# A change to a kernel

A Trainium2 kernel in raw Bass. Each change is traced through the code before it is run; then its result is given, and at the end why.

## The inputs

From the reference program:

~~~python
kernel_name = 'mk_vit_tower_cls_d1_tok_img768_r4_37ea9d'
~~~

The reference program's inputs, by name, type and shape:

~~~text
x: float32 [8, 3, 128, 128]
cls_tok: float32 [1, 1, 192]
L0_tok_patch_w: float32 [192, 3, 16, 16]
L0_tok_patch_b: float32 [192]
L0_tok_ln_g: float32 [192]
L0_tok_ln_b: float32 [192]
L0_tok_qkv_w: float32 [192, 576]
L0_tok_qkv_b: float32 [576]
L0_tok_proj_w: float32 [192, 192]
L0_tok_proj_b: float32 [192]
L0_tok_ff1_w: float32 [192, 768]
L0_tok_ff1_b: float32 [768]
L0_tok_ff2_w: float32 [768, 192]
L0_tok_ff2_b: float32 [192]
L0_attn_qkv_w: float32 [576, 192]
L0_attn_proj_w: float32 [192, 192]
L0_attn_proj_b: float32 [192]
L0_attn_rand_matrix: float32 [12, 16, 32]
L0_ffn_norm1_w: float32 [192]
L0_ffn_norm1_b: float32 [192]
L0_ffn_qkv_w: float32 [576, 192]
L0_ffn_qkv_b: float32 [576]
L0_ffn_proj_w: float32 [192, 192]
L0_ffn_proj_b: float32 [192]
L0_ffn_norm2_w: float32 [192]
L0_ffn_norm2_b: float32 [192]
L0_ffn_w_gate: float32 [192, 8]
L0_ffn_W1: float32 [8, 192, 768]
L0_ffn_b1: float32 [8, 768]
L0_ffn_W2: float32 [8, 768, 192]
L0_ffn_b2: float32 [8, 192]
~~~

## The kernel

This version passes the check below. Parts that the changes do not touch are left out, as marked.

~~~python
from contextlib import ExitStack
import numpy as np
import concourse.bass as bass
from concourse import mybir
F32 = mybir.dt.float32
F32R = mybir.dt.float32r
ALU = mybir.AluOpType
ACT = mybir.ActivationFunctionType
AXX = mybir.AxisListType.X
IMAGES = 8
PATCHES = 64
TOKENS = PATCHES + 1
D = 192
CH = 96
KC = D // CH
HEADS = 12
HD = D // HEADS
PAD = 32
HPC = 128 // PAD
HC = HEADS // HPC
HIDDEN = 768
FC = HIDDEN // 128
EXPERTS = 8
GROUPS = 2
GI = IMAGES // GROUPS
ALL = IMAGES * TOKENS
NG = GI * TOKENS
GATE_ROWS = 104
GATE_TILES = ALL // GATE_ROWS
EPS = 1e-5
DENOM_EPS = 1e-12
FEATURES = 2 * HD
SCALE = float(HD) ** -0.5
COLS96 = ["patch_b", "tok_ln_g", "tok_ln_b", "tok_ff2_b", "tok_proj_b", "perf_proj_b",
          "n1_w", "n1_b", "ffn_proj_b", "n2_w", "n2_b", "cls"]
COLS128 = [("tok_ff1_b", FC), ("tok_q_b", HC), ("tok_k_b", HC), ("tok_v_b", HC),
           ("ffn_q_b", HC), ("ffn_k_b", HC), ("ffn_v_b", HC), ("b1", EXPERTS * FC),
           ("feat_add", 1), ("feat_mul", 1)]
def build_tower(nc, dram, out):
    ctx = ExitStack()
    with ctx:
        def sem(name):
            return ctx.enter_context(nc.semaphore(name))
# ... lines 44 to 48 left out
        def place(name, shape, at, dt=F32):
            return nc.alloc_sbuf_tensor_at(name, shape, dt, offset=at)
        def own(name, shape, dt=F32):
# ... lines 52 to 58 stand in the diff
        mean_w = own("mean_w", [CH, CH])
        cols96 = own("cols96", [CH, 2 * len(COLS96)])
        cols128 = own("cols128", [128, sum(w for _, w in COLS128)])
        w_gate = own("w_gate", [CH, KC, EXPERTS])
        b2 = own("b2", [EXPERTS, D])
        proj_b_eff = own("proj_b_eff", [CH, 2, KC])
        eps_col = own("eps_col", [CH, 1])
# ... lines 66 to 75 left out
        x2 = own("x2", [CH, KC, ALL])
        xp = own("xp", [CH, KC, ALL])
        nrm = own("nrm", [CH, KC, ALL])
        at_xc = reserve(4 * KC * ALL)
        at_sq = reserve(4 * KC * ALL)
        at_z = reserve(4 * KC * ALL)
        xc = place("xc", [CH, KC, ALL], at_xc)
# ... lines 83 to 88 stand in the diff
        x1 = xp
        at_s1 = reserve(4 * (2 * KC * HIDDEN + 2 * FC * D))
# ... lines 91 to 99 left out
        wv = {"tok": tok_place("tok_wv", [CH, KC, D])}
        wo = {"tok": tok_place("tok_wo", [128, HC, D])}
        for blk in ("perf", "ffn"):
# ... lines 103 to 107 left out
        at_u = reserve(4 * 4 * FC * ALL)
        patches = place("patches", [128, FC, IMAGES * PATCHES], at_u + 4 * FC * ALL)
        patch_w = place("patch_w", [128, FC, D], at_u + 4 * 2 * FC * ALL)
        hid = place("hid", [128, FC, IMAGES * PATCHES], at_u)
        kbd = place("kbd", [128, HC, HPC, ALL], at_u + 4 * FC * ALL)
        qT = place("qT", [128, HC, ALL], at_u + 4 * 3 * FC * ALL)
        oT = place("oT", [128, HC, ALL], at_u + 4 * 3 * FC * ALL + 4 * HC * ALL)
        prob = place("prob", [TOKENS, HEADS, TOKENS], at_u)
        eprob = place("eprob", [TOKENS, HEADS, TOKENS], at_u + 3136)
        probT = place("probT", [TOKENS, HEADS, TOKENS], at_u + 6272)
# ... lines 118 to 125 stand in the diff
        rowmax = own("rowmax", [TOKENS, HEADS])
        den = own("den", [128, HC, TOKENS])
        rden = own("rden", [128, HC, TOKENS])
        lden = own("lden", [128, HC, TOKENS])
        kfeat = own("kfeat", [TOKENS, HC * 128])
        kvbd = own("kvbd", [128, HC, 128])
        w1f = own("w1f", [CH, KC, HIDDEN])
        w2f = own("w2f", [128, FC, D])
        n1, n2 = 4 * KC * HIDDEN, 4 * FC * D
        at_s = [reserve(2 * n1 + 2 * n2), at_s1]
        w1h = [place(f"w1h{s}", [CH, KC, HIDDEN], at_s[s], F32R) for s in range(2)]
        w1l = [place(f"w1l{s}", [CH, KC, HIDDEN], at_s[s] + n1, F32R) for s in range(2)]
# ... lines 138 to 145 stand in the diff
        xl = own("xl", [CH, KC, ALL], F32R)
        logit = own("logit", [GATE_ROWS, GATE_TILES, EXPERTS])
        cmp_gt = own("cmp_gt", [GATE_ROWS, GATE_TILES, EXPERTS, EXPERTS])
        cmp_eq = own("cmp_eq", [GATE_ROWS, GATE_TILES, EXPERTS, EXPERTS])
        rank = own("rank", [GATE_ROWS, GATE_TILES * EXPERTS])
        gsum = own("gsum", [GATE_ROWS, GATE_TILES])
# ... lines 152 to 166 stand in the diff
        id0_ready = sem("id0_ready")
        consts_set = sem("consts_set")
# ... lines 169 to 171 left out
        ln_var = sem("ln_var")
# ... lines 173 to 178 stand in the diff
        ff2_ready = sem("ff2_ready")
# ... lines 180 to 185 left out
        q_copied = sem("q_copied")
        x_copied = sem("x_copied")
        s_ready = sem("s_ready")
        max_ready = sem("max_ready")
        sub_done = sem("sub_done")
        exp_done = sem("exp_done")
        pt_ready = sem("pt_ready")
        pt_taken = sem("pt_taken")
        v_ready = sem("v_ready")
        v_taken = sem("v_taken")
        o_ready = sem("o_ready")
        den_ready = sem("den_ready")
        den_log = sem("den_log")
        rden_ready = sem("rden_ready")
        o_done = sem("o_done")
# ... lines 201 to 203 left out
        proj_taken = sem("proj_taken")
# ... lines 205 to 211 left out
        kv_ready = sem("kv_ready")
        kv_taken = sem("kv_taken")
        clamp_done = sem("clamp_done")
        perf_vready = sem("perf_vready")
        perf_vtaken = sem("perf_vtaken")
        perf_oready = sem("perf_oready")
        perf_den = sem("perf_den")
        perf_rden = sem("perf_rden")
        perf_odone = sem("perf_odone")
        xh_ready = sem("xh_ready")
        xl_ready = sem("xl_ready")
        gl_ready = sem("gl_ready")
        gchain = sem("gchain")
        gexp = sem("gexp")
        gt_ready = sem("gt_ready")
        gt_taken = sem("gt_taken")
# ... lines 228 to 235 left out
        e1_ready = sem("e1_ready")
        e1_gelu = sem("e1_gelu")
        gated = sem("gated")
        h_hi = sem("h_hi")
        h_lo = sem("h_lo")
        y_ready = sem("y_ready")
        base_ready = sem("base_ready")
        out_ready = sem("out_ready")
        stored = sem("stored")
        block = ctx.enter_context(nc.Block())
        def cols(g, tokens):
            return slice(g * GI * tokens, (g + 1) * GI * tokens)
        MEAN, VAR, PT0, VB, OB = (4, 5), (6, 7), 3, 5, 6
# ... lines 249 to 254 stand in the diff
                    sp.dma_start(w1f[:], dram["w1"][0]).then_inc(w1_loaded, 16)
                    sp.dma_start(w2f[:], dram["w2"][0]).then_inc(w2_loaded, 16)
            sp.wait_ge(gt_taken, 2)
            sp.dma_start(gates_dram, gates_T[:]).then_inc(g_stored, 16)
            sp.wait_ge(g_stored, 16)
            sp.dma_start(gate_b[0][:], gates_dram[0:1, :].partition_broadcast(128)).then_inc(g_loaded[0], 16)
            def next_expert(u, s, row):
                sp.wait_ge(w1_lo, u)
                sp.dma_start(w1f[:], row(dram["w1"])).then_inc(w1_loaded, 16)
                sp.wait_ge(w2_lo, u)
                sp.dma_start(w2f[:], row(dram["w2"])).then_inc(w2_loaded, 16)
# ... lines 266 to 268 left out
            sp.dma_start(gate_b[1][:], gates_dram[1:2, :].partition_broadcast(128)).then_inc(g_loaded[1], 16)
            next_expert(1, 1, lambda w: w[1])
            with sp.Fori(0, (EXPERTS - 2) // 2) as i:
                for s in range(2):
                    u = 2 * i + (2 + s)
                    sp.wait_ge(gated, FC * (u - 1))
                    next_gates(u, s)
                    next_expert(u, s, lambda w: w[bass.ds(u, 1)].rearrange("o p k n -> (o p) k n"))
            for g in range(GROUPS):
                sp.wait_ge(out_ready, g + 1)
                sp.dma_start(out[:, :, cols(g, TOKENS)], outbuf[:, :, cols(g, TOKENS)]).then_inc(stored, 16)
            sp.wait_ge(stored, 16 * GROUPS)
        @block.gpsimd
        def _(pool):
# ... lines 283 to 297 left out
            def lo2(s, u):
                pool.wait_ge(w2_hi, u + 1)
                nc.gpsimd.tensor_tensor(w2l[s][:], w2f[:], w2h[s][:].bitcast(F32), ALU.subtract).then_inc(w2_lo, 1)
# ... lines 301 to 303 left out
            pool.wait_ge(f_done, 2 * GROUPS * HC)
# ... lines 305 to 310 stand in the diff
                lo2(s, u)
            iteration(0, 0)
# ... lines 313 to 317 left out
        def _(act):
            def layernorm(n, T):
                for g in range(GROUPS):
                    c = cols(g, T)
                    act.wait_ge(ln_xc, GROUPS * n + g + 1)
                    if n:
                        act.wait_ge(ln_var, GROUPS * n)
                    nc.scalar.activation(sq[:, :, c], xc[:, :, c], ACT.Square).then_inc(ln_sq, 1)
                for g in range(GROUPS):
                    c = cols(g, T)
                    v = GROUPS * n + g + 1
                    act.wait_ge(ln_var, v)
                    nc.scalar.activation(rstd[:, c], ps[0:CH, VAR[g], 0:GI * T], ACT.Ln,
# ... lines 331 to 343 stand in the diff
                        t = (f * GROUPS + g) * FC + m
                        act.wait_ge(ff1_ready, t + 1)
                        nc.scalar.activation(hid[:, m, cols(g, PATCHES)], ps[:, t % 4, 0:GI * PATCHES],
                                             ACT.Gelu_apprx_tanh, bias=col("tok_ff1_b", m)).then_inc(ff1_gelu, 1)
# ... lines 348 to 354 left out
            def attention(a, T):
                def exp(b):
                    n = IMAGES * a + b
                    act.wait_ge(sub_done, n + 1)
                    act.wait_ge(pt_ready, n)
                    nc.scalar.activation(eprob[0:T, :, 0:T], prob[0:T, :, 0:T], ACT.Exp,
                                         scale=SCALE).then_inc(exp_done, 1)
                def take_v(b):
                    n = IMAGES * a + b
                    act.wait_ge(v_ready, n + 1)
                    nc.scalar.copy(vpad[0:T, :, 0:HD],
                                   ps[0:T, VB, 0:D].rearrange("p (h d) -> p h d", d=HD)).then_inc(v_taken, 1)
                def take_pt(b):
                    n = IMAGES * a + b
                    act.wait_ge(pt_ready, n + 1)
                    half = HEADS // 2
                    for j in range(2):
                        last = nc.scalar.copy(
                            probT[0:T, half * j:half * (j + 1), 0:T],
                            ps[0:T, PT0 + j, 0:half * T].rearrange("p (h t) -> p h t", t=T))
                    last.then_inc(pt_taken, 1)
                def reciprocal(b):
                    n = IMAGES * a + b
                    act.wait_ge(den_ready, n + 1)
                    nc.scalar.activation(lden[:, :, 0:T], den[:, :, 0:T], ACT.Ln).then_inc(den_log, 1)
                    act.wait_ge(den_log, n + 1)
                    nc.scalar.activation(rden[:, :, 0:T], lden[:, :, 0:T], ACT.Exp,
# ... lines 382 to 393 stand in the diff
            exp_and_log()
            act.wait_ge(loaded["cols96"], 16)
            for g in range(GROUPS):
                for m in range(KC):
                    act.wait_ge(patch_ready, 2 * g + m + 1)
                    last = nc.scalar.activation(tokx[:, m, cols(g, PATCHES)],
                                                ps[0:CH, 2 * g + m, 0:GI * PATCHES], ACT.Identity,
                                                bias=vec("patch_b", m))
# ... lines 402 to 414 left out
            for g in range(GROUPS):
                for c in range(2 * HC):
# ... lines 417 to 420 left out
                    nc.scalar.activation(flin[:, t % 2, :], ps[:, t % 4, 0:NG], ACT.Identity,
                                         scale=col("feat_mul", 0), bias=col("feat_add", 0)).then_inc(f_lin, 1)
            for g in range(GROUPS):
                for c in range(HC):
                    t = HC * g + c
# ... lines 426 to 431 stand in the diff
                act.wait_ge(perf_vready, b + 1)
# ... lines 433 to 447 stand in the diff
                act.wait_ge(w1_loaded, 16 * (u + 1))
                nc.scalar.copy(w1h[s][:], w1f[:]).then_inc(w1_hi, 1)
# ... lines 450 to 475 stand in the diff
                for g in range(GROUPS):
                    c, v = cols(g, T), GROUPS * n + g + 1
                    wait_src(g)
                    dve.wait_ge(ln_mean, v)
                    mean = ps[0:CH, MEAN[g], 0:GI * T].unsqueeze(1).to_broadcast([CH, KC, GI * T])
                    nc.vector.tensor_tensor(xc[:, :, c], src[:, :, c], mean, ALU.subtract).then_inc(ln_xc, 1)
                for g in range(GROUPS):
                    c, v = cols(g, T), GROUPS * n + g + 1
                    dve.wait_ge(ln_rstd, v)
                    dve.wait_ge(ln_xc, v)
                    r = rstd[:, c].unsqueeze(1).to_broadcast([CH, KC, GI * T])
                    nc.vector.tensor_tensor((dst or z)[:, :, c], xc[:, :, c], r, ALU.mult).then_inc(ln_z, 1)
            def take_k(a, T, bias):
                for g in range(GROUPS):
                    for c in range(HC):
                        t = (a * GROUPS + g) * HC + c
                        dve.wait_ge(k_ready, t + 1)
                        nc.vector.scalar_tensor_tensor(
                            kbd[:, c, :, cols(g, T)],
                            ps[:, 2 + t % 2, 0:GI * T].unsqueeze(1).to_broadcast([128, HPC, GI * T]),
                            col(bias, c),
                            headmask[:].unsqueeze(2).to_broadcast([128, HPC, GI * T]),
# ... lines 498 to 505 stand in the diff
                                            AXX, ALU.max).then_inc(max_ready, 1)
                    dve.wait_ge(max_ready, n + 1)
                    dve.wait_ge(exp_done, n)
                    m = rowmax[0:T, :].rearrange("p (c h) -> p c h", c=HC).unsqueeze(3).to_broadcast(
                        [T, HC, HPC, T])
# ... lines 511 to 530 stand in the diff
                        dve.wait_ge(proj_ready, 4 * p + 2 * g + m + 1)
                        fn(m, cols(g, T), ps[0:CH, 4 + 2 * g + m, 0:GI * T]).then_inc(proj_taken, 1)
            def proj_bias(i, name):
                dve.wait_ge(pbe_ready, i + 1)
                nc.vector.tensor_tensor(proj_b_eff[:, i, :], ps[0:CH, 7, 0:KC], vec(name),
                                        ALU.add).then_inc(pbe_done, 1)
# ... lines 537 to 542 stand in the diff
                last = nc.vector.tensor_scalar(pos_b[:, c, :], pos[:, c, :], vec("tok_ln_b", c), None, ALU.add)
            last.then_inc(posb_ready, 1)
            layernorm(0, PATCHES, tokx, lambda g: dve.wait_ge(tokx_ready, g + 1))
            dve.wait_ge(posb_ready, 1)
            for g in range(GROUPS):
                c = cols(g, PATCHES)
                dve.wait_ge(ln_z, g + 1)
# ... lines 550 to 576 left out
            layernorm(1, TOKENS, h, lambda g: dve.wait_ge(ff2_taken, 4 + 2 * (g + 1)), nrm)
            for g in range(GROUPS):
                for c in range(2 * HC):
                    t = 2 * HC * g + c
                    dve.wait_ge(f_lin, t + 1)
# ... lines 582 to 622 stand in the diff
                ins.then_inc(gchain, 1)
                dve.wait_ge(gchain, steps[0])
# ... lines 625 to 631 stand in the diff
            step(nc.vector.tensor_tensor(cmp_eq[:], other, own_e, ALU.is_equal))
            step(nc.vector.tensor_tensor(cmp_eq[:], cmp_eq[:],
# ... lines 634 to 645 left out
            step(nc.vector.tensor_tensor(gates[:], gates[:],
# ... lines 647 to 663 stand in the diff
                iteration(2 * i + 1, 1, i)
# ... lines 665 to 674 left out
        def _(pe):
            def product(dst, pairs):
                for i, (lhsT, rhs) in enumerate(pairs):
                    last = nc.tensor.matmul(dst, lhsT, rhs, start=i == 0, stop=i == len(pairs) - 1)
                return last
            def layernorm(n, T, src, wait_src):
                for g in range(GROUPS):
                    wait_src(g)
                    product(ps[0:CH, MEAN[g], 0:GI * T],
                            [(mean_w[:], src[:, k, cols(g, T)]) for k in range(KC)]).then_inc(ln_mean, 1)
                for g in range(GROUPS):
                    pe.wait_ge(ln_sq, GROUPS * n + g + 1)
                    product(ps[0:CH, VAR[g], 0:GI * T],
                            [(mean_w[:], sq[:, k, cols(g, T)]) for k in range(KC)]).then_inc(ln_var, 1)
# ... lines 689 to 721 left out
            def values(b, k, T, blk, bank, taken, before, done):
                pe.wait_ge(x_copied, IMAGES * k + b + 1)
                if not (isinstance(b, int) and before + b == 0):
                    pe.wait_ge(taken, before + b)
# ... lines 726 to 776 stand in the diff
                    for m in range(KC):
                        product(ps[0:CH, 4 + 2 * g + m, 0:GI * T],
                                [(wo[blk][:, c, m * CH:(m + 1) * CH], oT[:, c, cols(g, T)])
                                 for c in range(HC)]).then_inc(proj_ready, 1)
# ... lines 781 to 792 stand in the diff
            feed_forward(0, id0, lambda g: pe.wait_ge(id0_ready, g + 1))
            have("tok_wq", "tok_wk", "tok_wv", "tok_wo", "ident", "cols128")
            queries_keys(0, "tok", PATCHES, ffo, lambda g: pe.wait_ge(ff2_taken, 2 * (g + 1)))
            value_bias("tok", "tok_v_b")
            attention(0, 0, PATCHES, "tok")
            project("tok", PATCHES, lambda g: pe.wait_ge(o_done, GI * (g + 1)))
            feed_forward(1, x1, lambda g: pe.wait_ge(proj_taken, 2 * (g + 1)))
# ... lines 800 to 856 left out
            keys_values(IMAGES - 1)
# ... lines 858 to 887 stand in the diff
                    pe.wait_ge(e1_gelu, t - 1)
# ... lines 889 to 896 left out
                last.then_inc(e1_ready, 1)
            def second_layer(u, s, m, last_expert=False):
                pe.wait_ge(h_lo, FC * u + m + 1)
                for g in range(GROUPS):
                    c = cols(g, TOKENS)
                    for o in range(KC):
# ... lines 903 to 911 stand in the diff
                pe.wait_ge(w1_lo, u + 1)
                for m in range(FC):
                    first_layer(u, s, m)
                    if m == 0:
                        pe.wait_ge(w2_lo, u)
                    second_layer(u - 1, 1 - s, m)
            pe.wait_ge(xl_ready, GROUPS)
# ... lines 919 to 924 stand in the diff
            iteration(EXPERTS - 1, 1)
            pe.wait_ge(w2_lo, EXPERTS)
            for m in range(FC):
                second_layer(EXPERTS - 1, 1, m, last_expert=True)
# ... lines 929 to 936 left out
def layout(a):
# ... lines 938 to 959 left out
    for blk, w, p in (("tok", a["L0_tok_qkv_w"], a["L0_tok_proj_w"]),
                      ("perf", a["L0_attn_qkv_w"].T, a["L0_attn_proj_w"].T),
                      ("ffn", a["L0_ffn_qkv_w"].T, a["L0_ffn_proj_w"].T)):
# ... lines 963 to 987 left out
    for blk, bias in (("tok", a["L0_tok_qkv_b"]), ("ffn", a["L0_ffn_qkv_b"])):
        for i, n in enumerate("qkv"):
            v128[f"{blk}_{n}_b"] = pad_vec(bias[i * D:(i + 1) * D])
    o["cols128"] = np.concatenate([v128[n] for n, _ in COLS128], axis=1)
# ... lines 992 to 998 stand in the diff
    o["mean_w"] = np.full((CH, CH), 1.0 / D, np.float32)
    return {k: np.ascontiguousarray(v, dtype=np.float32) for k, v in o.items()}
def kernel(**inputs):
# ... lines 1002 to 1004 left out
    arrays, dram = {}, {}
    for name, v in layout({k: np.asarray(v) for k, v in inputs.items()}).items():
        arrays[f"in_{name}"] = v
        dram[name] = nc.dram_tensor(f"in_{name}", v.shape, F32, kind="ExternalInput").ap()
# ... lines 1009 to 1012 left out
~~~

## The check

Each version is built for the chip and then run in the instruction-level simulator with its race detector on. The run must end, and the outputs must be finite and agree with the reference within bounds. A version can fail by a data race, a semaphore race, a deadlock, NaN or inf, wrong values, a read of memory that it has not written, or a refusal by the build. The simulator fills memory that was never written with NaN and refuses most reads of bytes that still belong to an earlier tile.

## Change 1, to the kernel above

~~~diff
--- before.py
+++ after.py
@@ -52,7 +52,6 @@
             return place(name, shape, reserve(4 * int(np.prod(shape[1:]))), dt)
         ident = own("ident", [128, 128])
         headmask = own("headmask", [128, HPC])
-        blockmask = own("blockmask", [128, 128])
         earlier = own("earlier", [128, EXPERTS, EXPERTS])
         pos = own("pos", [CH, KC, PATCHES])
         pos_b = own("pos_b", [CH, KC, PATCHES])
@@ -83,6 +82,7 @@
         sq = place("sq", [CH, KC, ALL], at_sq)
         z = place("z", [CH, KC, ALL], at_z)
         rstd = own("rstd", [CH, ALL])
+        rstd2 = place("rstd2", [CH, ALL], at_sq)
         tokx = place("tokx", [CH, KC, IMAGES * PATCHES], at_z)
         id0 = x2
         ffo = nrm
@@ -118,8 +118,9 @@
         fq = place("fq", [128, HC, ALL], at_u + 4 * FC * ALL)
         fk = place("fk", [128, HC, ALL], at_u + 4 * FC * ALL + 4 * HC * ALL)
         flin = place("flin", [128, 2, NG], at_u + 4 * FC * ALL + 8 * HC * ALL)
-        hh = [place(f"hh{s}", [128, FC, ALL], at_u + 4 * s * FC * ALL, F32R) for s in range(2)]
-        hl = [place(f"hl{s}", [128, FC, ALL], at_u + 4 * (2 + s) * FC * ALL, F32R) for s in range(2)]
+        hg = place("hg", [128, FC, ALL], at_u)
+        hh = place("hh", [128, FC, ALL], at_u + 4 * FC * ALL, F32R)
+        hl = place("hl", [128, FC, ALL], at_u + 4 * 2 * FC * ALL, F32R)
         q_img = own("q_img", [128, HC, TOKENS])
         x_img = own("x_img", [CH, KC, TOKENS])
         vpad = own("vpad", [TOKENS, HEADS, PAD])
@@ -138,8 +139,7 @@
         w2h = [place(f"w2h{s}", [128, FC, D], at_s[s] + 2 * n1, F32R) for s in range(2)]
         w2l = [place(f"w2l{s}", [128, FC, D], at_s[s] + 2 * n1 + n2, F32R) for s in range(2)]
         gate_b = [own(f"gate_b{s}", [128, ALL]) for s in range(2)]
-        hg = place("hg", [128, ALL], at_xc)
-        gh = place("gh", [128, ALL], at_xc + 4 * ALL)
+        gh = place("gh", [128, ALL], at_xc)
         gates_T = place("gates_T", [EXPERTS, ALL], at_sq)
         outbuf = z
         xh = own("xh", [CH, KC, ALL], F32R)
@@ -152,15 +152,17 @@
         gates = own("gates", [GATE_ROWS, GATE_TILES, EXPERTS])
         ps = ctx.enter_context(nc.psum_tensor("ps", [128, 8, 512], F32))
         gates_dram = nc.dram_tensor("gates_by_expert", [EXPERTS, ALL], F32, kind="Internal").ap()
-        loads = [("patches", patches), ("patch_w", patch_w), ("cols96", cols96), ("mean_w", mean_w),
+        PS = FC // 2
+        loads = [("cols96", cols96), ("mean_w", mean_w),
                  ("pos", pos), ("ff1_w", ff1_w), ("cols128", cols128), ("ff2_w", ff2_w),
                  ("tok_wq", wq["tok"]), ("tok_wk", wk["tok"]), ("headmask", headmask), ("ident", ident),
                  ("tok_wv", wv["tok"]), ("tok_wo", wo["tok"]),
                  ("perf_wq", wq["perf"]), ("perf_wk", wk["perf"]), ("rand_w", rand_w),
-                 ("perf_wv", wv["perf"]), ("blockmask", blockmask), ("perf_wo", wo["perf"]),
+                 ("perf_wv", wv["perf"]), ("perf_wo", wo["perf"]),
                  ("ffn_wq", wq["ffn"]), ("ffn_wk", wk["ffn"]), ("ffn_wv", wv["ffn"]),
                  ("ffn_wo", wo["ffn"]), ("w_gate", w_gate), ("earlier", earlier), ("b2", b2)]
         loaded = {name: sem(f"loaded_{name}") for name, _ in loads}
+        loaded |= {f"{name}{i}": sem(f"loaded_{name}{i}") for name in ("patch_w", "patches") for i in range(PS)}
         patch_ready = sem("patch_ready")
         tokx_ready = sem("tokx_ready")
         posb_ready = sem("posb_ready")
@@ -173,6 +175,11 @@
         ln_log = sem("ln_log")
         ln_rstd = sem("ln_rstd")
         ln_z = sem("ln_z")
+        twice_half = sem("twice_half")
+        twice_var = sem("twice_var")
+        twice_log = sem("twice_log")
+        twice_rstd = sem("twice_rstd")
+        twice_z = sem("twice_z")
         aff = sem("aff")
         ff1_ready = sem("ff1_ready")
         ff1_gelu = sem("ff1_gelu")
@@ -249,6 +256,10 @@
         KLB, PVB, KVB, POB = 0, 1, 2, 3
         @block.sync
         def _(sp):
+            for i in range(PS):
+                k = slice(2 * i, 2 * i + 2)
+                sp.dma_start(patch_w[:, k], dram["patch_w"][:, k]).then_inc(loaded[f"patch_w{i}"], 16)
+                sp.dma_start(patches[:, k], dram["patches"][:, k]).then_inc(loaded[f"patches{i}"], 16)
             for name, dst in loads:
                 sp.dma_start(dst[:], dram[name]).then_inc(loaded[name], 16)
                 if name == "tok_wo":
@@ -305,6 +316,11 @@
             copies(TOKENS, fk, nrm, kl_ready, perf_vready, 0)
             pool.wait_ge(q_taken, 2 * GROUPS * HC)
             copies(TOKENS, qT, nrm, s_ready, v_ready, IMAGES)
+            for g in range(GROUPS):
+                c = cols(g, TOKENS)
+                pool.wait_ge(xh_ready, g + 1)
+                nc.gpsimd.tensor_tensor(xl[:, :, c], nrm[:, :, c], xh[:, :, c].bitcast(F32),
+                                        ALU.subtract).then_inc(xl_ready, 1)
             def iteration(u, s, last=False):
                 if not last:
                     lo1(1 - s, u + 1)
@@ -331,13 +347,13 @@
                                          bias=eps_col[:, 0:1]).then_inc(ln_log, 1)
                     act.wait_ge(ln_log, v)
                     nc.scalar.activation(rstd[:, c], rstd[:, c], ACT.Exp, scale=-0.5).then_inc(ln_rstd, 1)
-            def affine(n, i, w, b):
-                for g in range(GROUPS):
-                    act.wait_ge(ln_z, GROUPS * n + g + 1)
+            def affine(ready, before, w, b, dst, done):
+                for g in range(GROUPS):
+                    act.wait_ge(ready, before + g + 1)
                     for c in range(KC):
-                        last = nc.scalar.activation(nrm[:, c, cols(g, TOKENS)], z[:, c, cols(g, TOKENS)],
+                        last = nc.scalar.activation(dst[:, c, cols(g, TOKENS)], z[:, c, cols(g, TOKENS)],
                                                     ACT.Identity, scale=vec(w, c), bias=vec(b, c))
-                    last.then_inc(aff, 1)
+                    last.then_inc(done, 1)
             def gelus(f):
                 for g in range(GROUPS):
                     for m in range(FC):
@@ -382,12 +398,12 @@
                                          scale=-1.0).then_inc(rden_ready, 1)
                 exp(0)
                 take_v(0)
-                with act.Fori(0, IMAGES - 1) as b:
+                take_pt(0)
+                with act.Fori(1, IMAGES) as b:
+                    exp(b)
+                    reciprocal(b - 1)
+                    take_v(b)
                     take_pt(b)
-                    exp(b + 1)
-                    reciprocal(b)
-                    take_v(b + 1)
-                take_pt(IMAGES - 1)
                 reciprocal(IMAGES - 1)
             def exp_and_log():
                 nc.scalar.preload_act_table_set("natural_log_exp_and_others")
@@ -426,6 +442,14 @@
                     act.wait_ge(qf_ready, t + 1)
                     nc.scalar.activation(qT[:, c, cols(g, TOKENS)], ps[:, 4 + t % 2, 0:NG],
                                          ACT.Exp).then_inc(qf_done, 1)
+            def take_kv(b):
+                act.wait_ge(kv_ready, b + 1)
+                for j in range(HPC):
+                    r = slice(PAD * j, PAD * (j + 1))
+                    last = nc.scalar.activation(
+                        kvbd[r, :, r], ps[r, KVB, 0:HC * 128].rearrange("p (c n) -> p c n", c=HC)[:, :, r],
+                        ACT.Copy, scale=1.0 / FEATURES)
+                last.then_inc(kv_taken, 1)
             def key_features(b):
                 act.wait_ge(kl_ready, b + 1)
                 nc.scalar.activation(kfeat[:], ps[0:TOKENS, KLB, 0:HC * 128], ACT.Exp).then_inc(kf_done, 1)
@@ -433,15 +457,24 @@
                 nc.scalar.copy(vpad[:, :, 0:HD],
                                ps[0:TOKENS, PVB, 0:D].rearrange("p (h d) -> p h d", d=HD)
                                ).then_inc(perf_vtaken, 1)
-            with act.Fori(0, IMAGES) as b:
-                key_features(b)
+            key_features(0)
+            with act.Fori(0, IMAGES - 1) as b:
+                take_kv(b)
+                key_features(b + 1)
+            take_kv(IMAGES - 1)
             layernorm(2, TOKENS)
-            layernorm(3, TOKENS)
-            affine(3, 0, "n1_w", "n1_b")
+            for g in range(GROUPS):
+                c = cols(g, TOKENS)
+                act.wait_ge(twice_var, g + 1)
+                nc.scalar.activation(rstd2[:, c], rstd2[:, c], ACT.Ln, bias=eps_col[:, 0:1]).then_inc(twice_log, 1)
+                act.wait_ge(twice_log, g + 1)
+                nc.scalar.activation(rstd2[:, c], rstd2[:, c], ACT.Exp, scale=-0.5).then_inc(twice_rstd, 1)
+            affine(twice_z, 0, "n1_w", "n1_b", nrm, aff)
             take_q(1, TOKENS, "ffn_q_b")
             attention(1, TOKENS)
-            layernorm(4, TOKENS)
-            affine(4, 1, "n2_w", "n2_b")
+            layernorm(3, TOKENS)
+            affine(ln_z, 3 * GROUPS, "n2_w", "n2_b", nrm, aff)
+            affine(ln_z, 3 * GROUPS, "n2_w", "n2_b", xh, xh_ready)
             act.wait_ge(gchain, 8)
             nc.scalar.activation(gates[:], logit[:], ACT.Exp).then_inc(gexp, 1)
             def hi1(s, u):
@@ -450,26 +483,33 @@
             def hi2(s, u):
                 act.wait_ge(w2_loaded, 16 * (u + 1))
                 nc.scalar.copy(w2h[s][:], w2f[:]).then_inc(w2_hi, 1)
-            def iteration(u, s, last=False):
+            def rounded(u, m):
+                t = FC * u + m
+                act.wait_ge(gated, t + 1)
+                nc.scalar.copy(hh[:, m, :], gh[:]).then_inc(h_hi, 1)
+            def gelu(u, m):
+                t = FC * u + m
+                act.wait_ge(e1_ready, t + 1)
+                p = 2 * (m % 2)
+                first = sum(w for _, w in COLS128[:7])
+                nc.scalar.activation(hg[:, m, :].rearrange("p (g t) -> p g t", g=GROUPS), ps[:, p:p + 2, 0:NG],
+                                     ACT.Gelu, bias=cols128[:, bass.ds(first + t, 1)]).then_inc(e1_gelu, 1)
+            def iteration(u, s, first=False, last=False):
                 for m in range(FC):
-                    t = FC * u + m
-                    act.wait_ge(e1_ready, t + 1)
-                    p = 2 * (m % 2)
-                    i = sum(w for _, w in COLS128[:7])
-                    act_b = cols128[:, bass.ds(i + t, 1)]
-                    nc.scalar.activation(hg[:].rearrange("p (g t) -> p g t", g=GROUPS), ps[:, p:p + 2, 0:NG],
-                                         ACT.Gelu, bias=act_b).then_inc(e1_gelu, 1)
-                    act.wait_ge(gated, t + 1)
-                    nc.scalar.copy(hh[s][:, m, :], gh[:]).then_inc(h_hi, 1)
+                    if not first:
+                        rounded(u - 1, m)
+                    gelu(u, m)
                     if m == 1 and not last:
                         hi1(1 - s, u + 1)
                     if m == 3:
                         hi2(s, u)
-            iteration(0, 0)
+            iteration(0, 0, first=True)
             with act.Fori(0, (EXPERTS - 2) // 2) as i:
                 iteration(2 * i + 1, 1)
                 iteration(2 * i + 2, 0)
             iteration(EXPERTS - 1, 1, last=True)
+            for m in range(FC):
+                rounded(EXPERTS - 1, m)
         @block.vector
         def _(dve):
             def layernorm(n, T, src, wait_src, dst=None):
@@ -498,8 +538,8 @@
                             ALU.add, ALU.mult).then_inc(k_taken, 1)
             shuffle = [HD + i % HD for i in range(PAD)]
             def attention(a, T):
-                def centre(b):
-                    n = IMAGES * a + b
+                first = IMAGES * a
+                def centre(n):
                     dve.wait_ge(s_ready, n + 1)
                     sc = ps[0:T, 0:HC, 0:HPC * T].rearrange("p c (h t) -> p c h t", t=T)
                     nc.vector.tensor_reduce(rowmax[0:T, :].rearrange("p (c h) -> p c h", c=HC), sc,
@@ -511,20 +551,21 @@
                     nc.vector.tensor_tensor(
                         prob[0:T, :, 0:T].rearrange("p (c h) t -> p c h t", c=HC), sc, m,
                         ALU.subtract).then_inc(sub_done, 1)
-                def normalise(b):
-                    n = IMAGES * a + b
-                    dve.wait_ge(consts_set, 2)
-                    dve.wait_ge(o_ready, n + 1)
+                def normalise(n1):
+                    dve.wait_ge(consts_set, 3)
+                    dve.wait_ge(o_ready, n1)
                     o = ps[:, OB, 0:HC * T].rearrange("p (c t) -> p c t", t=T)
                     nc.vector.stream_shuffle(den[:, :, 0:T], o, shuffle).then_inc(den_ready, 1)
-                    dve.wait_ge(rden_ready, n + 1)
-                    nc.vector.tensor_tensor(oT[:, :, bass.ds(b * T, T)], o, rden[:, :, 0:T],
+                    dve.wait_ge(rden_ready, n1)
+                    nc.vector.tensor_tensor(oT[:, :, bass.ds((n1 - first - 1) * T, T)], o, rden[:, :, 0:T],
                                             ALU.mult).then_inc(o_done, 1)
-                centre(0)
-                with dve.Fori(0, IMAGES - 1) as b:
-                    centre(b + 1)
-                    normalise(b)
-                normalise(IMAGES - 1)
+                centre(first)
+                centre(first + 1)
+                with dve.Fori(first + 1, first + IMAGES - 1) as n:
+                    centre(n + 1)
+                    normalise(n)
+                normalise(first + IMAGES - 1)
+                normalise(first + IMAGES)
             def take_proj(p, T, fn):
                 for g in range(GROUPS):
                     for m in range(KC):
@@ -537,6 +578,7 @@
                 dve.wait_ge(pbe_done, i + 1)
             nc.vector.memset(vpad[:], 1.0).then_inc(consts_set, 1)
             nc.vector.memset(eps_col[:], EPS).then_inc(consts_set, 1)
+            nc.vector.memset(kvbd[:], 0.0).then_inc(consts_set, 1)
             dve.wait_ge(loaded["pos"], 16)
             dve.wait_ge(loaded["cols96"], 16)
             for c in range(KC):
@@ -582,41 +624,41 @@
                     dst = fq if c < HC else fk
                     nc.vector.tensor_tensor(dst[:, c % HC, cols(g, TOKENS)], flin[:, t % 2, :],
                                             ps[:, t % 4, 0:NG], ALU.mult).then_inc(f_done, 1)
-            dve.wait_ge(loaded["blockmask"], 16)
-            with dve.Fori(0, IMAGES) as b:
-                dve.wait_ge(kv_ready, b + 1)
-                nc.vector.tensor_tensor(
-                    kvbd[:], ps[:, KVB, 0:HC * 128].rearrange("p (c n) -> p c n", c=HC),
-                    blockmask[:].unsqueeze(1).to_broadcast([128, HC, 128]), ALU.mult).then_inc(kv_taken, 1)
-                dve.wait_ge(consts_set, 2)
-                dve.wait_ge(perf_oready, b + 1)
+            with dve.Fori(1, IMAGES + 1) as n:
+                dve.wait_ge(consts_set, 3)
+                dve.wait_ge(perf_oready, n)
                 o = ps[:, POB, 0:HC * TOKENS].rearrange("p (c t) -> p c t", t=TOKENS)
                 nc.vector.stream_shuffle(den[:], o, shuffle).then_inc(perf_den, 1)
-                dve.wait_ge(perf_den, b + 1)
+                dve.wait_ge(perf_den, n)
                 nc.vector.tensor_scalar(rden[:], den[:], DENOM_EPS, None, ALU.max).then_inc(clamp_done, 1)
-                dve.wait_ge(clamp_done, b + 1)
+                dve.wait_ge(clamp_done, n)
                 nc.vector.reciprocal(lden[:], rden[:]).then_inc(perf_rden, 1)
-                dve.wait_ge(perf_rden, b + 1)
-                nc.vector.tensor_tensor(oT[:, :, bass.ds(b * TOKENS, TOKENS)], o, lden[:],
+                dve.wait_ge(perf_rden, n)
+                nc.vector.tensor_tensor(oT[:, :, bass.ds((n - 1) * TOKENS, TOKENS)], o, lden[:],
                                         ALU.mult).then_inc(perf_odone, 1)
             take_proj(1, TOKENS, lambda m, c, p: nc.vector.scalar_tensor_tensor(
                 h[:, m, c], p, vec("perf_proj_b", m), h[:, m, c], ALU.add, ALU.add))
             layernorm(2, TOKENS, h, lambda g: dve.wait_ge(proj_taken, 4 + 2 * (g + 1)), x2)
-            layernorm(3, TOKENS, x2, lambda g: dve.wait_ge(ln_z, 4 + g + 1))
+            for g in range(GROUPS):
+                c = cols(g, TOKENS)
+                nc.vector.tensor_tensor(rstd2[:, c], ps[0:CH, VAR[g], 0:NG], rstd[:, c], ALU.mult
+                                        ).then_inc(twice_half, 1)
+                dve.wait_ge(twice_half, g + 1)
+                nc.vector.tensor_tensor(rstd2[:, c], rstd2[:, c], rstd[:, c], ALU.mult).then_inc(twice_var, 1)
+            for g in range(GROUPS):
+                c = cols(g, TOKENS)
+                dve.wait_ge(twice_rstd, g + 1)
+                dve.wait_ge(ln_z, 2 * GROUPS + g + 1)
+                nc.vector.tensor_tensor(z[:, :, c], x2[:, :, c],
+                                        rstd2[:, c].unsqueeze(1).to_broadcast([CH, KC, NG]),
+                                        ALU.mult).then_inc(twice_z, 1)
             take_k(1, TOKENS, "ffn_k_b")
             proj_bias(1, "ffn_proj_b")
             attention(1, TOKENS)
             take_proj(2, TOKENS, lambda m, c, p: nc.vector.scalar_tensor_tensor(
                 xp[:, m, c], p, proj_b_eff[:, 1, m:m + 1], x2[:, m, c], ALU.add, ALU.add))
-            layernorm(4, TOKENS, xp, lambda g: dve.wait_ge(proj_taken, 8 + 2 * (g + 1)))
+            layernorm(3, TOKENS, xp, lambda g: dve.wait_ge(proj_taken, 8 + 2 * (g + 1)))
             nc.vector.tensor_tensor(h[:], h[:], xp[:], ALU.add).then_inc(base_ready, 1)
-            for g in range(GROUPS):
-                c = cols(g, TOKENS)
-                dve.wait_ge(aff, GROUPS + g + 1)
-                nc.vector.tensor_copy(xh[:, :, c], nrm[:, :, c]).then_inc(xh_ready, 1)
-                dve.wait_ge(xh_ready, g + 1)
-                nc.vector.tensor_tensor(xl[:, :, c], nrm[:, :, c], xh[:, :, c].bitcast(F32),
-                                        ALU.subtract).then_inc(xl_ready, 1)
             steps = [0]
             def step(ins):
                 steps[0] += 1
@@ -625,7 +667,7 @@
             TT, EE = GATE_TILES, EXPERTS
             dve.wait_ge(gl_ready, 1)
             dve.wait_ge(loaded["earlier"], 16)
-            step(nc.vector.tensor_copy(logit[:], ps[0:GATE_ROWS, 0, 0:TT * EE].rearrange("p (t e) -> p t e", e=EE)))
+            step(nc.vector.tensor_copy(logit[:], ps[0:GATE_ROWS, 4, 0:TT * EE].rearrange("p (t e) -> p t e", e=EE)))
             other = logit[:].unsqueeze(2).to_broadcast([GATE_ROWS, TT, EE, EE])
             own_e = logit[:].unsqueeze(3).to_broadcast([GATE_ROWS, TT, EE, EE])
             step(nc.vector.tensor_tensor(cmp_gt[:], other, own_e, ALU.is_gt))
@@ -647,17 +689,18 @@
                                          gsum[:].unsqueeze(2).to_broadcast([GATE_ROWS, TT, EE]), ALU.mult))
             dve.wait_ge(gt_ready, 1)
             n = 4 * GATE_ROWS
-            nc.vector.tensor_copy(gates_T[:, 0:n], ps[0:EE, 2, 0:n]).then_inc(gt_taken, 1)
-            nc.vector.tensor_copy(gates_T[:, n:ALL], ps[0:EE, 3, 0:GATE_ROWS]).then_inc(gt_taken, 1)
+            nc.vector.tensor_copy(gates_T[:, 0:n], ps[0:EE, 5, 0:n]).then_inc(gt_taken, 1)
+            nc.vector.tensor_copy(gates_T[:, n:ALL], ps[0:EE, 6, 0:GATE_ROWS]).then_inc(gt_taken, 1)
             def iteration(u, s, turn):
                 dve.wait_ge(g_loaded[s], 16 * (turn + 1))
                 for m in range(FC):
                     t = FC * u + m
                     dve.wait_ge(e1_gelu, t + 1)
-                    dve.wait_ge(h_lo, t)
-                    nc.vector.tensor_tensor(gh[:], hg[:], gate_b[s][:], ALU.mult).then_inc(gated, 1)
+                    if not (isinstance(t, int) and t == 0):
+                        dve.wait_ge(h_lo, t)
+                    nc.vector.tensor_tensor(gh[:], hg[:, m, :], gate_b[s][:], ALU.mult).then_inc(gated, 1)
                     dve.wait_ge(h_hi, t + 1)
-                    nc.vector.tensor_tensor(hl[s][:, m, :], gh[:], hh[s][:, m, :].bitcast(F32),
+                    nc.vector.tensor_tensor(hl[:, m, :], gh[:], hh[:, m, :].bitcast(F32),
                                             ALU.subtract).then_inc(h_lo, 1)
             iteration(0, 0, 0)
             with dve.Fori(0, (EXPERTS - 2) // 2) as i:
@@ -726,51 +769,62 @@
                 product(ps[0:T, bank, 0:D],
                         [(x_img[:, c, 0:T], wv[blk][:, c, :]) for c in range(KC)]).then_inc(done, 1)
             def attention(a, k, T, blk):
-                def scores(b):
-                    n = IMAGES * a + b
-                    pe.wait_ge(q_copied, IMAGES * k + b + 1)
-                    pe.wait_ge(sub_done, n)
+                first = IMAGES * a
+                def scores(n):
+                    pe.wait_ge(q_copied, n + IMAGES * (k - a) + 1)
+                    if not (isinstance(n, int) and n == 0):
+                        pe.wait_ge(sub_done, n)
                     for c in range(HC):
                         last = nc.tensor.matmul(
                             ps[0:T, c, 0:HPC * T].rearrange("p (h t) -> p h t", t=T),
-                            q_img[:, c, 0:T], kbd[:, c, :, bass.ds(b * T, T)], start=True, stop=True)
+                            q_img[:, c, 0:T], kbd[:, c, :, bass.ds((n - first) * T, T)], start=True, stop=True)
                     last.then_inc(s_ready, 1)
-                def transposes(b):
-                    n = IMAGES * a + b
+                def vals(n):
+                    pe.wait_ge(x_copied, n + IMAGES * (k - a) + 1)
+                    if not (isinstance(n, int) and n == 0):
+                        pe.wait_ge(v_taken, n)
+                    product(ps[0:T, VB, 0:D],
+                            [(x_img[:, c, 0:T], wv[blk][:, c, :]) for c in range(KC)]).then_inc(v_ready, 1)
+                def transposes(n):
                     have("ident")
                     pe.wait_ge(exp_done, n + 1)
+                    if not (isinstance(n, int) and n == 0):
+                        pe.wait_ge(pt_taken, n)
                     for i in range(HEADS):
                         j, o = divmod(i, HEADS // 2)
                         last = nc.tensor.transpose(ps[0:T, PT0 + j, o * T:(o + 1) * T], eprob[0:T, i, 0:T],
                                                    ident[0:T, 0:T])
                     last.then_inc(pt_ready, 1)
-                def weigh(b):
-                    n = IMAGES * a + b
+                def output_free(n1):
+                    if not (isinstance(n1, int) and n1 == 1):
+                        pe.wait_ge(o_done, n1 - 1)
+                def weigh(n1):
                     pe.wait_ge(consts_set, 1)
-                    pe.wait_ge(pt_taken, n + 1)
-                    pe.wait_ge(v_taken, n + 1)
-                    if not (isinstance(n, int) and n == 0):
-                        pe.wait_ge(o_done, n)
+                    pe.wait_ge(pt_taken, n1)
+                    pe.wait_ge(v_taken, n1)
                     for i in range(HEADS):
                         c, j = divmod(i, HPC)
                         last = nc.tensor.matmul(ps[PAD * j:PAD * (j + 1), OB, c * T:(c + 1) * T],
                                                 vpad[0:T, i, :], probT[0:T, i, 0:T], start=True, stop=True)
                     last.then_inc(o_ready, 1)
-                def vals(b):
-                    values(b, k, T, blk, VB, v_taken, IMAGES * a, v_ready)
+                def step(n, last=False):
+                    if not last:
+                        scores(n + 1)
+                    output_free(n)
+                    vals(n)
+                    weigh(n)
+                    transposes(n)
                 pe.wait_ge(k_taken, GROUPS * HC * (a + 1))
-                def step(b):
-                    scores(b + 1)
-                    transposes(b)
-                    weigh(b)
-                    vals(b + 1)
-                scores(0)
-                vals(0)
-                step(0)
-                with pe.Fori(1, IMAGES - 1) as b:
-                    step(b)
-                transposes(IMAGES - 1)
-                weigh(IMAGES - 1)
+                scores(first)
+                scores(first + 1)
+                vals(first)
+                transposes(first)
+                step(first + 1)
+                with pe.Fori(first + 2, first + IMAGES - 1) as n:
+                    step(n)
+                step(first + IMAGES - 1, last=True)
+                output_free(first + IMAGES)
+                weigh(first + IMAGES)
             def project(blk, T, wait_src):
                 for g in range(GROUPS):
                     wait_src(g)
@@ -781,12 +835,16 @@
             def have(*names):
                 for name in names:
                     pe.wait_ge(loaded[name], 16)
-            have("patches", "patch_w")
-            for g in range(GROUPS):
-                for m in range(KC):
-                    product(ps[0:CH, 2 * g + m, 0:GI * PATCHES],
-                            [(patch_w[:, k, m * CH:(m + 1) * CH], patches[:, k, cols(g, PATCHES)])
-                             for k in range(FC)]).then_inc(patch_ready, 1)
+            for k in range(FC):
+                if k % 2 == 0:
+                    have(f"patch_w{k // 2}", f"patches{k // 2}")
+                for g in range(GROUPS):
+                    for m in range(KC):
+                        last = nc.tensor.matmul(ps[0:CH, 2 * g + m, 0:GI * PATCHES],
+                                                patch_w[:, k, m * CH:(m + 1) * CH],
+                                                patches[:, k, cols(g, PATCHES)], start=k == 0, stop=k == FC - 1)
+                        if k == FC - 1:
+                            last.then_inc(patch_ready, 1)
             have("mean_w")
             layernorm(0, PATCHES, tokx, lambda g: pe.wait_ge(tokx_ready, g + 1))
             have("ff1_w", "ff2_w")
@@ -858,30 +916,31 @@
             perf_out(IMAGES - 1)
             project("perf", TOKENS, lambda g: pe.wait_ge(perf_odone, GI * (g + 1)))
             layernorm(2, TOKENS, h, lambda g: pe.wait_ge(proj_taken, 4 + 2 * (g + 1)))
-            layernorm(3, TOKENS, x2, lambda g: pe.wait_ge(ln_z, 4 + g + 1))
             have("ffn_wq", "ffn_wk", "ffn_wv", "ffn_wo", "w_gate", "b2")
             queries_keys(1, "ffn", TOKENS, nrm, lambda g: pe.wait_ge(aff, g + 1))
             value_bias("ffn", "ffn_v_b")
             attention(1, 2, TOKENS, "ffn")
             project("ffn", TOKENS, lambda g: pe.wait_ge(o_done, IMAGES + GI * (g + 1)))
-            layernorm(4, TOKENS, xp, lambda g: pe.wait_ge(proj_taken, 8 + 2 * (g + 1)))
+            layernorm(3, TOKENS, xp, lambda g: pe.wait_ge(proj_taken, 8 + 2 * (g + 1)))
             pe.wait_ge(aff, 2 * GROUPS)
             for t in range(GATE_TILES):
-                last = product(ps[0:GATE_ROWS, 0, t * EXPERTS:(t + 1) * EXPERTS],
+                last = product(ps[0:GATE_ROWS, 4, t * EXPERTS:(t + 1) * EXPERTS],
                                [(nrm[:, k, t * GATE_ROWS:(t + 1) * GATE_ROWS], w_gate[:, k, :])
                                 for k in range(KC)])
             last.then_inc(gl_ready, 1)
-            pe.wait_ge(gchain, 13)
-            for t in range(GATE_TILES):
-                bank, o = (2, t * GATE_ROWS) if t < 4 else (3, 0)
-                last = nc.tensor.transpose(ps[0:EXPERTS, bank, o:o + GATE_ROWS], gates[:, t, :],
-                                           ident[0:GATE_ROWS, 0:GATE_ROWS])
-            last.then_inc(gt_ready, 1)
-            pe.wait_ge(gt_taken, 2)
-            for g in range(GROUPS):
-                for m in range(KC):
-                    nc.tensor.matmul(ps[0:CH, 4 + 2 * g + m, 0:NG], b2[:, m * CH:(m + 1) * CH],
-                                     gates_T[:, cols(g, TOKENS)], start=True, stop=False)
+            def gates_by_expert():
+                pe.wait_ge(gchain, 13)
+                for t in range(GATE_TILES):
+                    bank, o = (5, t * GATE_ROWS) if t < 4 else (6, 0)
+                    last = nc.tensor.transpose(ps[0:EXPERTS, bank, o:o + GATE_ROWS], gates[:, t, :],
+                                               ident[0:GATE_ROWS, 0:GATE_ROWS])
+                last.then_inc(gt_ready, 1)
+            def second_biases():
+                pe.wait_ge(gt_taken, 2)
+                for g in range(GROUPS):
+                    for m in range(KC):
+                        nc.tensor.matmul(ps[0:CH, 4 + 2 * g + m, 0:NG], b2[:, m * CH:(m + 1) * CH],
+                                         gates_T[:, cols(g, TOKENS)], start=True, stop=False)
             def first_layer(u, s, m):
                 t = FC * u + m
                 if not (isinstance(t, int) and t < 2):
@@ -903,9 +962,9 @@
                         w = slice(o * CH, (o + 1) * CH)
                         dst = ps[0:CH, 4 + 2 * g + o, 0:NG]
                         end = last_expert and m == FC - 1
-                        nc.tensor.matmul(dst, w2h[s][:, m, w], hh[s][:, m, c], start=False, stop=False)
-                        nc.tensor.matmul(dst, w2h[s][:, m, w], hl[s][:, m, c], start=False, stop=False)
-                        last = nc.tensor.matmul(dst, w2l[s][:, m, w], hh[s][:, m, c], start=False, stop=end)
+                        nc.tensor.matmul(dst, w2h[s][:, m, w], hh[:, m, c], start=False, stop=False)
+                        nc.tensor.matmul(dst, w2h[s][:, m, w], hl[:, m, c], start=False, stop=False)
+                        last = nc.tensor.matmul(dst, w2l[s][:, m, w], hh[:, m, c], start=False, stop=end)
                         if end:
                             last.then_inc(y_ready, 1)
             def iteration(u, s, last=False):
@@ -919,6 +978,9 @@
             pe.wait_ge(w1_lo, 1)
             for m in range(FC):
                 first_layer(0, 0, m)
+                if m == 3:
+                    gates_by_expert()
+            second_biases()
             with pe.Fori(0, (EXPERTS - 2) // 2) as i:
                 iteration(2 * i + 1, 1)
                 iteration(2 * i + 2, 0)
@@ -992,7 +1054,6 @@
     head = np.arange(128) // PAD
     o["ident"] = np.eye(128, dtype=np.float32)
     o["headmask"] = (head[:, None] == np.arange(HPC)[None, :]).astype(np.float32)
-    o["blockmask"] = (head[:, None] == head[None, :]).astype(np.float32) / FEATURES
     e = np.arange(EXPERTS)
     o["earlier"] = np.broadcast_to((e[None, :] < e[:, None]).astype(np.float32), (128, EXPERTS, EXPERTS))
     o["pos"] = rows(positions().T, CH)
~~~

### Trace

1. The hunks in order.
- `blockmask` goes; `rstd2` is laid at `at_sq`.
- `hg` becomes [128, FC, ALL] at `at_u`. `hh` and `hl` become single buffers at +12480 and +24960 bytes. `gh` moves to `at_xc`.
- Patch loads split into three pairs with their own semaphores. Five `twice_*` semaphores are added.
- The `xl` subtract moves to GpSimd; `xh` is written by ScalarE.
- Attention gets a deeper pipeline on PE and VectorE (banks 0-2, 3/4, 5, 6). `kvbd` is cleared once and its diagonal blocks written by ScalarE.
- The second of two layernorms is replaced by `rstd2`. Gate banks become 4, 5, 6, with transposes after `first_layer(0, 0, 3)`.
- In the experts, rounding lags gelu by one expert on ScalarE.

2. Patches. PS=3, slices 0:2, 2:4, 4:6. PE waits pair `k // 2` at k=0,2,4. Four accumulation groups are open, but in banks 0, 1, 2, 3, one each, so no `start` clears another's bits. `patch_ready` rises in order 1..4, as `2 * g + m + 1` expects. Closed.

3. Attention, a=0. PE: scores 0, scores 1 (`sub_done` 1), vals 0, transposes 0, then step(1): scores 2, vals 1, weigh(1), transposes 1. Is `vpad` of image 0 overwritten by take_v(1) while weigh(1) reads it? ScalarE does exp(1), then reciprocal(0), which waits `den_ready` 1; that follows `o_ready` 1, so weigh(1) is complete. The same closes `probT`. VectorE centre(2) needs `exp_done` 2; exp(1) needs `sub_done` 2 and `pt_ready` 1, both already issued. No cycle. Middle n=4: weigh(4) waits `o_done` 3, transposes(4) waits `pt_taken` 4. Last: step(7, last=True), then weigh(8) with `o_done` 7; VectorE ends with normalise(7), normalise(8). For a=1, k=2, `q_copied` for n=8 is 8+8+1=17, and scores(8) waits `sub_done` 8. Counts agree.

4. `kvbd`. The memset is the third `consts_set`. take_kv(0) follows `sub_done` waits of the first attention, which VectorE issues after the memset, and VectorE is FIFO. Off-diagonal zeros are thus ordered through `kv_taken`. Could take_kv(b+1) overwrite what `perf_out(b)` reads? It waits `kv_ready` b+2; whether PE issues `perf_out(b)` before `keys_values(b+1)` is in left-out lines. The printed tail runs `keys_values(IMAGES - 1)` and then `perf_out(IMAGES - 1)`. Left open, no finding.

5. `rstd2` over `sq`. VectorE writes it after waiting `ln_rstd` 5 and 6, which follow `ln_var`, so PE has read `sq`. The in-place second multiply waits `twice_half`. ScalarE waits `twice_var`, VectorE `twice_rstd`. The arithmetic is right: x2 has zero mean and variance var·rstd². VAR banks 6/7 are next written by PE after `aff`, which follows all of this. `layernorm(3)` counts start at 7 on each semaphore, matching `3 * GROUPS`.

6. `xl` on GpSimd waits `xh_ready` g+1. ScalarE writes both groups of `nrm` before `xh`, and its queue is strict FIFO, so `nrm` is also complete. All operands are in SBUF, legal for GpSimd. Closed.

7. Gate stage, is there a deadlock? ScalarE after gelu(0,1) runs `hi1(1, 1)`, which waits `w1_loaded` 32; that load follows `gt_taken` 2, and so `gt_ready`, issued after first_layer(0,0,3). That layer has t=3 and waits `e1_gelu` 2, exactly what gelus 0 and 1 gave. It resolves. Bank 4 is overwritten by `second_biases` only after `gt_taken` 2, hence after the logit copy. Biases use start=True before any second layer.

8. Single expert buffers. `hg[:, m]`: gelu(u,m) follows rounded(u-1,m), which waited `gated` for (u-1,m), so VectorE has read it. `gh`: VectorE waits `h_lo` t, which follows `h_hi` t, so both readers are done. The `hh`/`hl` area overlays `kbd`, last read long before `e1_ready`. Placement closes.

9. `hh[:, m]` write against PE's read for the previous expert. PE iteration(u): `first_layer(u, s, m)` then `second_layer(u - 1, 1 - s, m)`. ScalarE issues rounded(u,m) in iteration u+1, after gelu(u,5).
- First, u=1, m=0..4: gelu(1,5) waits `e1_ready` 12, from first_layer(1,5), issued after second_layer(0,4). The Trainium skill's TensorE page states that matmuls complete in program order. Ordered.
- u=1, m=5: rounded(1,5) follows gelu(2,4), which waits `e1_ready` 17, issued after second_layer(0,5). Ordered.
- Middle, u=4, m=5: gelu(5,4) waits `e1_ready` 35, after second_layer(3,5). Ordered.
- Last, u=7: the tail is `for m in range(FC): rounded(EXPERTS - 1, m)`, without gelus between. For m=0..4, gelu(7,5) waited `e1_ready` 48, issued after second_layer(6,4). Ordered.
- u=7, m=5: rounded(7,5) waits `gated` 48. Does this imply that second_layer(6,5) has finished reading `hh[:, 5, :]`?

10. Following that: `gated` 48 needs `e1_gelu` 48 and `h_lo` 47. `e1_gelu` 48 needs `e1_ready` 48, posted by first_layer(7,5), which PE issues before second_layer(6,5). `h_lo` 47 comes from VectorE after `h_hi` 47, ScalarE's rounded(7,4), again fed by `gated` 47. No PE increment later than `e1_ready` 48 enters the chain. second_layer increments only under `if end:`, true only for the last expert's m=5, and that waits `h_lo` 48. So completion of second_layer(6,5) is never signalled before the write.

11. The pair is therefore unordered: PE reads `hh[:, 5, c]` of expert 6, ScalarE writes `hh[:, 5, :]` of expert 7. VectorE's write of `hl[:, 5, :]` at t=47 has the same gap against the `w2h` by `hl` matmuls. Could SP or GpSimd supply an order? They feed weights and gates by `w1_lo`, `w2_lo` and `gated`; none is raised by PE. In the old code, expert 7 wrote slot 1, whose expert 5 readers ended before `e1_ready` 48, so two slots covered it. In time, the five earlier ScalarE/VectorE rounds probably outlast the twelve matmuls, so values may well come out right; the order is still absent.

12. Weighing. Attention, the layernorm shortcut and the gate stage close; `kvbd` reuse rests on unseen lines. The slot reduction leaves one pair with no semaphore path, on every schedule, at the tail of the experts. A race detector should report this as a data race on `hh` (or `hl`) at m=5 of the last expert. The remaining chance of passing is that it only sees accesses that overlap in simulated time.

Verdict before the run: it fails with a data race (chance of passing: 21 in 100).

### Result

The version deadlocked.

~~~text
DeadlockException: Deadlock detected!
simulate(): machine quiescent with 32 timeline(s) still parked — deadlock:
  core 0 I-1239: parked on SemWait { wait: SyncWait { sync_type: semaphore, id: 211, ant_name: Some("h_hi"), wait_mode: sem_ge_imm, wait_value: Some(3), wait_reg: None }, receive_overhead_ns: 7 }
  core 0 I-2466: parked on SemWait { wait: SyncWait { sync_type: semaphore, id: 212, ant_name: Some("h_lo"), wait_mode: sem_ge_reg, wait_value: None, wait_reg: Some("PE_tmp_2463") }, receive_overhead_ns: 29 }
  core 0 I-3000: parked on SemWait { wait: SyncWait { sync_type: semaphore, id: 210, ant_name: Some("gated"), wait_mode: sem_ge_reg, wait_value: None, wait_reg: Some("SP_tmp_185") }, receive_overhead_ns: 0 }
  core 0 I-320: parked on SemWait { wait: SyncWait { sync_type: semaphore, id: 204, ant_n
~~~

## Trying a fix

The message, cut after the fourth entry, shows `h_hi` awaited at 3: VectorE at t=2, expert 0. ScalarE runs rounded(0,0), gelu(1,0), rounded(0,1), gelu(1,1), then `hi1(0, 2)`, which needs `w1_loaded` 48. SP first waits `gated` 6 for u=2, but `gated` stops at 3 without rounded(0,2). The lagged `rounded(u - 1, m)` beside `if m == 1 and not last:` closes the cycle. With SP's weight load left behind its `gated` wait, `gated` 6u needs rounded(u-1,4), so `hi1` must follow it; m=4 is then the earliest place. Weakening SP's wait would expose `gate_b`. Step 11's gap is also real: rounded(7,5) lacks a completion of second_layer(6,5). PE must signal those reads; waiting on ScalarE before `h_hi` 48 covers `hh` and `hl` together.

~~~diff
--- before.py
+++ after.py
@@ -246,4 +246,5 @@
         h_hi = sem("h_hi")
         h_lo = sem("h_lo")
+        h_used = sem("h_used")
         y_ready = sem("y_ready")
         base_ready = sem("base_ready")
@@ -500,5 +501,5 @@
                         rounded(u - 1, m)
                     gelu(u, m)
-                    if m == 1 and not last:
+                    if m == 4 and not last:
                         hi1(1 - s, u + 1)
                     if m == 3:
@@ -510,4 +511,6 @@
             iteration(EXPERTS - 1, 1, last=True)
             for m in range(FC):
+                if m == FC - 1:
+                    act.wait_ge(h_used, GROUPS * KC * (EXPERTS - 1))
                 rounded(EXPERTS - 1, m)
         @block.vector
@@ -968,4 +971,6 @@
                         if end:
                             last.then_inc(y_ready, 1)
+                        elif m == FC - 1:
+                            last.then_inc(h_used, 1)
             def iteration(u, s, last=False):
                 pe.wait_ge(w1_lo, u + 1)
~~~

At m=4 rounded(u-1,4) has fed `h_lo` 6u-1, so `gated` 6u and the next weight load can proceed; `hi2` at m=3 needs only the earlier load. `h_used` rises by four per expert over seven experts, reaching 28, the awaited count, and second_layer(6,5) needs only `h_lo` 42. The remaining risks are one more semaphore, the left-out lines of the GpSimd and SP loops, and the `kvbd` reuse that step 4 left open. Passing is likely. Chance of passing: 84 in 100.

The patched version passed the check.

The run confirms that the cycle is gone in the simulator; the patched version was not run on a chip. By the printed lines, moving `next_expert` above SP's `gated` wait, with `next_gates` left behind that wait, would also break the cycle; part of that code is left out. No run tested the `h_used` hunks alone. The forecast's "needs only `h_lo` 42" is false: second_layer(6,5) also stands behind first_layer(7,5), which waits for `e1_gelu` 46.

## Why change 1 failed

An engine may not wait for a load whose issue depends on work that stands later in that engine's own queue. Before the change, ScalarE's `iteration(0, 0)` rounded all of expert 0, so SP's `gated` wait could pass before expert 1 began. A chip would hang too: the Trainium skill's page on debugging hangs names unsatisfiable semaphore waits as a cause.

The trace in hindsight. Step 7 tested only the first prefetch, `hi1(1, 1)`, and closed with "It resolves." The next one, `hi1(0, 2)`, was never traced. Step 11 named SP's `gated` feed but did not ask what SP holds back while waiting.

Step 12 then ranked the race first, though the run stops in expert 1, long before expert 7.

The race of steps 9 to 11 holds on the code, but the failing run never reached it. The patched version orders those reads: `last.then_inc(h_used, 1)` and ScalarE's wait for 28 order the `hh` write, and `hl` follows through `h_hi`. Whether the detector would report the race without them was not run.

To carry over. When a change moves a consumer's work later in its queue, recount every wait that counts its progress, including those on the DMA queue, and run the first steady-state prefetch by hand to see whether the load it needs stands behind that delayed count.
